# Attention phase: router logits and expert-prefix sums moved to the start of the shared PSUM bank `ps_j`, with the ordering around them revised

A Trainium2 kernel in raw Bass, reviewed for correctness before it was run.

## The reference

~~~python
import numpy as np
import jax
import jax.numpy as jnp
def _softmax(x, axis=-1):
    return jax.nn.softmax(x, axis=axis)
def _gelu(x):
    return jax.nn.gelu(x, approximate=True)
def _silu(x):
    return jax.nn.silu(x)
def _sigmoid(x):
    return jax.nn.sigmoid(x)
def _layernorm(x, axis=-1, eps=1e-05):
    m = jnp.mean(x, axis=axis, keepdims=True)
    v = jnp.var(x, axis=axis, keepdims=True)
    return (x - m) / jnp.sqrt(v + eps)
def _scatter_add(tgt, idx, src, axis=0):
    return tgt.at[idx].add(src)
def _segment_sum(src, seg, n):
    return jax.ops.segment_sum(src, seg, n)
kernel_name = 'mk_early_fusion_d1_tok_img768_r4_d3c0bb'
def setup_inputs(seed: int=0):
    np.random.seed(seed)
    _w = jnp.asarray
    def _rec_inputs():
        import jax
        import jax.numpy as jnp
        _rk = jax.random.key(seed)
        x = -0.000147625 + 0.999875 * jax.random.normal(jax.random.fold_in(_rk, 1), (16, 3, 224, 224), jnp.float32)
        txt = 0.00880239 + 1.14618 * jax.random.normal(jax.random.fold_in(_rk, 2), (16, 128, 192), jnp.float32)
        return (x, txt)
    x, txt = _rec_inputs()
    def _L0_tok_setup():
        import jax, jax.numpy as jnp
        import numpy as np
        P = 16
        def _patchify(x):
            B, C, H, W = x.shape
            gh, gw = (H // P, W // P)
            x = x.reshape(B, C, gh, P, gw, P)
            x = x.transpose(0, 2, 4, 1, 3, 5)
            return x.reshape(B, gh * gw, C * P * P)
        key = jax.random.key(seed)
        k1, k2, k3, k4, k5 = jax.random.split(key, 5)
        B, C, H, W_ = (64, 3, 224, 224)
        D = 192
        Din = P * P * C
        seq = H // P * (W_ // P) + 1
        return {'x': jax.random.normal(k1, (B, C, H, W_), dtype=jnp.float32), 'W': jax.random.normal(k2, (D, Din), dtype=jnp.float32) * 0.02, 'b': jax.random.normal(k3, (D,), dtype=jnp.float32) * 0.02, 'class_token': jax.random.normal(k4, (D,), dtype=jnp.float32), 'pos_emb': jax.random.normal(k5, (seq, D), dtype=jnp.float32)}
    _L0_tok_all = _L0_tok_setup()
    _L0_tok_in = {k: v for k, v in _L0_tok_all.items() if k in ('W', 'b', 'class_token', 'pos_emb')}
    del _L0_tok_all
    def _L0_attn_setup():
        import jax, jax.numpy as jnp
        import numpy as np
        key = jax.random.key(seed)
        k1, k2, k3, k4, k5 = jax.random.split(key, 5)
        B, N, C = (16, 256, 192)
        x = jax.random.normal(k1, (B, N, C), dtype=jnp.float32)
        sc_token = jax.random.normal(k2, (1, 196, C), dtype=jnp.float32) * 0.02
        W_qkv = jax.random.normal(k3, (C, 3 * C), dtype=jnp.float32) * 0.02
        W_proj = jax.random.normal(k4, (C, C), dtype=jnp.float32) * 0.02
        b_proj = jax.random.normal(k5, (C,), dtype=jnp.float32) * 0.02
        return {'x': x, 'sc_token': sc_token, 'W_qkv': W_qkv, 'W_proj': W_proj, 'b_proj': b_proj}
    _L0_attn_all = _L0_attn_setup()
    _L0_attn_in = {k: v for k, v in _L0_attn_all.items() if k in ('sc_token', 'W_qkv', 'W_proj', 'b_proj')}
    del _L0_attn_all
    def _L0_ffn_setup():
        import jax, jax.numpy as jnp
        import numpy as np
        TOP_K = 2
        key = jax.random.key(seed)
        ks = jax.random.split(key, 5)
        B, S, D, H, E = (1, 512, 192, 768, 8)
        x = jax.random.normal(ks[0], (B, S, D), dtype=jnp.float32)
        gate_w = jax.random.normal(ks[1], (E, D), dtype=jnp.float32) * 0.02
        w1 = jax.random.normal(ks[2], (E, D, H), dtype=jnp.float32) * 0.02
        b1 = jnp.zeros((E, H), dtype=jnp.float32)
        w2 = jax.random.normal(ks[3], (E, H, D), dtype=jnp.float32) * 0.02
        b2 = jnp.zeros((E, D), dtype=jnp.float32)
        return {'x': x, 'gate_w': gate_w, 'w1': w1, 'b1': b1, 'w2': w2, 'b2': b2}
    _L0_ffn_all = _L0_ffn_setup()
    _L0_ffn_in = {k: v for k, v in _L0_ffn_all.items() if k in ('gate_w', 'w1', 'b1', 'w2', 'b2')}
    del _L0_ffn_all
    return {'x': x, 'txt': txt, 'L0_tok_W': _L0_tok_in['W'], 'L0_tok_b': _L0_tok_in['b'], 'L0_tok_class_token': _L0_tok_in['class_token'], 'L0_tok_pos_emb': _L0_tok_in['pos_emb'], 'L0_attn_sc_token': _L0_attn_in['sc_token'], 'L0_attn_W_qkv': _L0_attn_in['W_qkv'], 'L0_attn_W_proj': _L0_attn_in['W_proj'], 'L0_attn_b_proj': _L0_attn_in['b_proj'], 'L0_ffn_gate_w': _L0_ffn_in['gate_w'], 'L0_ffn_w1': _L0_ffn_in['w1'], 'L0_ffn_b1': _L0_ffn_in['b1'], 'L0_ffn_w2': _L0_ffn_in['w2'], 'L0_ffn_b2': _L0_ffn_in['b2']}
def reference(x, txt, L0_tok_W, L0_tok_b, L0_tok_class_token, L0_tok_pos_emb, L0_attn_sc_token, L0_attn_W_qkv, L0_attn_W_proj, L0_attn_b_proj, L0_ffn_gate_w, L0_ffn_w1, L0_ffn_b1, L0_ffn_w2, L0_ffn_b2):
    import jax
    import jax.numpy as jnp
    def _L0_tok_ref(x, W, b, class_token, pos_emb):
        import jax, jax.numpy as jnp
        import numpy as np
        P = 16
        def _patchify(x):
            B, C, H, W = x.shape
            gh, gw = (H // P, W // P)
            x = x.reshape(B, C, gh, P, gw, P)
            x = x.transpose(0, 2, 4, 1, 3, 5)
            return x.reshape(B, gh * gw, C * P * P)
        B = x.shape[0]
        patches = _patchify(x)
        tok = jnp.einsum('bnd,ed->bne', patches, W) + b
        cls = jnp.broadcast_to(class_token, (B, 1, class_token.shape[0]))
        emb = jnp.concatenate([cls, tok], axis=1)
        return emb + pos_emb[None, :, :]
    def _L0_attn_ref(x, sc_token, W_qkv, W_proj, b_proj):
        import jax, jax.numpy as jnp
        import numpy as np
        B, N, C = x.shape
        H = 12
        Dh = C // H
        scale = Dh ** (-0.5)
        xt = jnp.concatenate([x, jnp.broadcast_to(sc_token, (B,) + sc_token.shape[1:])], axis=1)
        N1 = xt.shape[1]
        qkv = (xt @ W_qkv).reshape(B, N1, 3, H, Dh)
        q = qkv[:, :, 0].transpose(0, 2, 1, 3)
        k = qkv[:, :, 1].transpose(0, 2, 1, 3)
        v = qkv[:, :, 2].transpose(0, 2, 1, 3)
        attn = jax.nn.softmax(jnp.einsum('bhqd,bhkd->bhqk', q, k) * scale, axis=-1)
        out = jnp.einsum('bhqk,bhkd->bhqd', attn, v)
        out = out.transpose(0, 2, 1, 3).reshape(B, N1, C)
        out = out[:, :N, :]
        return out @ W_proj + b_proj
    def _L0_ffn_ref(x, gate_w, w1, b1, w2, b2):
        import jax, jax.numpy as jnp
        import numpy as np
        TOP_K = 2
        B, S, D = x.shape
        E, _, H = w1.shape
        T = B * S
        K = TOP_K
        xf = x.reshape(T, D)
        logits = xf @ gate_w.T
        probs = jax.nn.softmax(logits, axis=-1)
        top_w, top_i = jax.lax.top_k(probs, K)
        top_w = top_w / (jnp.sum(top_w, axis=-1, keepdims=True) + 1e-09)
        flat_e = top_i.reshape(-1)
        flat_w = top_w.reshape(-1)
        tok_idx = jnp.repeat(jnp.arange(T), K)
        order = jnp.argsort(flat_e)
        se = flat_e[order]
        pt = tok_idx[order]
        pw = flat_w[order]
        counts = jax.ops.segment_sum(jnp.ones(T * K, jnp.int32), se, num_segments=E)
        starts = jnp.concatenate([jnp.zeros((1,), jnp.int32), jnp.cumsum(counts)[:-1]])
        pos = jnp.arange(T * K) - starts[se]
        cap = T * K
        padded = jnp.zeros((E, cap, D), x.dtype).at[se, pos].set(xf[pt])
        hidden = jax.nn.gelu(jnp.einsum('ecd,edh->ech', padded, w1) + b1[:, None, :], approximate=False)
        out = jnp.einsum('ech,ehd->ecd', hidden, w2) + b2[:, None, :]
        expert_out = out[se, pos] * pw[:, None]
        final = jnp.zeros((T, D), x.dtype).at[pt].add(expert_out)
        return final.reshape(B, S, D)
    h = _L0_tok_ref(x, L0_tok_W, L0_tok_b, L0_tok_class_token, L0_tok_pos_emb)
    h = jnp.concatenate([h, txt], axis=1)
    h = h + _L0_attn_ref(_layernorm(h, axis=-1), L0_attn_sc_token, L0_attn_W_qkv, L0_attn_W_proj, L0_attn_b_proj)
    h = h + _L0_ffn_ref(_layernorm(h, axis=-1), L0_ffn_gate_w, L0_ffn_w1, L0_ffn_b1, L0_ffn_w2, L0_ffn_b2)
    return h
_drawn_inputs = setup_inputs
def setup_inputs(seed=0):
    import zlib
    import numpy as np
    out = dict(_drawn_inputs(seed))
    spreads = {'L0_ffn_b1': (0.0, 1.174), 'L0_ffn_b2': (0.0, 0.38)}
    factors = {'L0_tok_b': 3.659,
     'L0_attn_sc_token': 64.0,
     'L0_attn_W_qkv': 8.0,
     'L0_attn_W_proj': 8.0,
     'L0_attn_b_proj': 9.663,
     'L0_ffn_w1': 2.998}
    for name, (base, spread) in spreads.items():
        noise = np.random.default_rng([zlib.crc32(name.encode()), seed]).standard_normal(out[name].shape)
        drawn = base * np.exp(spread * noise) if base else spread * noise
        out[name] = jnp.asarray(drawn.astype(out[name].dtype))
    for name, factor in factors.items():
        out[name] = (out[name] * factor).astype(out[name].dtype)
    return out
~~~

## The kernel before

This version failed with a data race:

~~~text
PsumBankConflict: PSUM bank conflict (core 0): PE WRITE(ps_j) and the earlier DVE READ(ps_j) both use PSUM bank 7, partitions 0-31, and nothing orders them: the earlier instruction is DVE instruction #277 and engine PE is only synchronized with DVE instructions through #275. Two engines may not access one 2048-byte PSUM bank within the same 32-partition quadrant at the same time, reads included and whether or not their bytes overlap (here partitions 0-127 on DVE and 0-127 on PE): the bank is one single-ported RAM per partition and the hardware does not arbitrate. On trn2 the NEFF runs to completion and NRT reports TRAINIUM_NC_ERROR_TYPE_PSUM_COLLISION (NRT_EXEC_COMPLETED_WITH_ERR, code 1004), a colliding read can return corrupted data and a colliding Activation or DVE write is mostly dropped; measured for every pairing of a PE write, an Activation read or write and a DVE read or write in one block, clean across quadrants and across banks. Order the two with a semaphore wait, or put them on different banks. (neuron-cc's scheduler fences such pairs, in a pass concourse does not run; Tile serializes the accesses to each PSUM bank.)
Prior Instruction I-6362 : DVE TensorTensor wait:S[base_step]>=R[DVE_tmp_6359] out=[dt.float32@base_set+8:[[32, 128], [1, 8]]] in=[dt.float32@ps_j_set+408:[[512, 128], [1, 8]], dt.float32@base_set:[[32, 128], [1, 8]]] op=AluOpType.add  update:S[base_step]++1
[cut]
~~~

Parts that the change does not touch are left out, as marked.

~~~python
import concourse.bass as bass
from concourse import mybir
from contextlib import ExitStack
import numpy as np
F32 = mybir.dt.float32
F32R = mybir.dt.float32r
I32 = mybir.dt.int32
U32 = mybir.dt.uint32
ALU = mybir.AluOpType
ACT = mybir.ActivationFunctionType
AX = mybir.AxisListType
B, CH, IMG, P = 16, 3, 224, 16
G = IMG // P
D, H, DH = 192, 12, 16
TXT = 128
SC = 196
NPATCH = G * G
N = NPATCH + 1 + TXT
NP = N + 1
ROWS = [NPATCH // 2, NPATCH // 2 + 1, TXT]
FIRST = [0, ROWS[0], ROWS[0] + ROWS[1]]
NT = 3
SCR = SC // 2
KD = D // 2
HG = 4
NG = H // HG
KC5 = NT + 2
PX = 8
E, HID, TOPK = 8, 768, 2
T = B * N
BLK = 256
NBLK = (T * TOPK + E * (BLK - 1)) // BLK
REG = T + BLK
XROWS = E * REG + BLK
ROW = D + 1
SCALE = float(DH) ** -0.5
LN_EPS = 1e-5
SKIP = 1 << 20
KMAX, KEXP = 126, 128
QK_SLOTS = (11, 12, 13, 14)
UNITS = [23, 25, 26, 27, 29, 30, 31, 32, 33, 35, 37, 38, 39, 41, 42, 43, 44, 46]
# ... lines 42 to 47 left out
def hold(eng):
    eng.nop(nofuse=True)
def unit_at(i, s):
    for b, slot in ((i + 1, s + 30), (i + 2, s)):
# ... lines 52 to 67 left out
def build(nc, x, txt, tok_w, tok_b, cls, pos, sc_tok, w_qkv, w_proj, b_proj, gate_w, w1, b1, w2, b2, out, stop=None):
    eq_d = nc.dram_tensor("eq_d", [2, 2, 2, H, DH, NP], F32, kind="Internal").ap()
    em_d = nc.dram_tensor("em_d", [2, 2, H, NP], F32, kind="Internal").ap()
    ec_d = nc.dram_tensor("ec_d", [2, H, DH, SC], F32, kind="Internal").ap()
    xs_d = nc.dram_tensor("xs_d", [XROWS, ROW], F32, kind="Internal").ap()
    ys_d = nc.dram_tensor("ys_d", [TOPK * T, D], F32, kind="Internal").ap()
    keep = ExitStack()
    sb = lambda st, name, shape, dt=F32: st.enter_context(nc.sbuf_tensor(name, shape, dt))
    pb = lambda st, name, shape: st.enter_context(nc.psum_tensor(name, shape, F32))
    sem = lambda st, name: st.enter_context(nc.semaphore(name))
    with keep:
        hs = sb(keep, "hs", [128, B, NT, D])
        gw = sb(keep, "gw", [128, B, NT, TOPK])
        ident = sb(keep, "ident", [128, 128])
        base = sb(keep, "base", [128, NT + 1, E])
        attend = ExitStack()
        with attend:
# ... lines 85 to 88 left out
            gt = sb(attend, "gt", [KD, 2, E])
            ut = sb(attend, "ut", [128, 128])
            ones = sb(attend, "ones", [128, 128])
            iota8 = sb(attend, "iota8", [128, E])
            halfneg = sb(attend, "halfneg", [128, NT])
# ... lines 94 to 126 left out
def setup(nc, sb, pb, sem, t):
    hs, ident, base = t["hs"], t["ident"], t["base"]
    wp, posb, wqkv, wpj, gt, ut, ones = (t[k] for k in "wp posb wqkv wpj gt ut ones".split())
    iota8, halfneg, ids, qs, ko, kc, va, vc, xt = (t[k] for k in "iota8 halfneg ids qs ko kc va vc xt".split())
    x, ec_d = t["x"], t["ec_d"]
    with ExitStack() as st:
# ... lines 133 to 146 left out
        JOBS = PX + 1 + 2 + 2 + 2
# ... lines 148 to 181 left out
        def _(pool):
            pool.memset(ident[:, :], 0.0).then_inc(zeroed, 1)
            pool.memset(ut[:, :], 0.0).then_inc(zeroed, 1)
            pool.wait_ge(zeroed, 2)
            pool.affine_select(out=ident[:, :], in_=ident[:, :], compare_op=ALU.not_equal, fill=1.0, base=0,
                               pattern=[[-1, 128]], channel_multiplier=1).then_inc(made, 1)
            pool.affine_select(out=ut[:, :], in_=ut[:, :], compare_op=ALU.is_ge, fill=1.0, base=0,
                               pattern=[[-1, 128]], channel_multiplier=1).then_inc(made, 1)
            pool.iota(iota8[:, :], pattern=[[1, E]], base=0, channel_multiplier=0,
                      allow_small_or_imprecise_dtypes=True).then_inc(made, 1)
            pool.iota(base[:, 0, :], pattern=[[REG, E]], base=0, channel_multiplier=0,
                      allow_small_or_imprecise_dtypes=True).then_inc(made, 1)
            for tile in range(NT):
                pool.iota(ids[:, tile, :], pattern=[[T, TOPK]], base=FIRST[tile], channel_multiplier=1,
                          allow_small_or_imprecise_dtypes=True).then_inc(made, 1)
            pool.memset(halfneg[:, :], -0.5).then_inc(made, 1)
            for p in range(2):
# ... lines 199 to 295 left out
def attention(nc, sb, pb, sem, t):
    hs, gw, ident, base = t["hs"], t["gw"], t["ident"], t["base"]
    wp, posb, wqkv, wpj, gt, ut, ones = (t[k] for k in "wp posb wqkv wpj gt ut ones".split())
    iota8, halfneg, ids, qs, ko, kc, va, vc, xt, img = (t[k] for k in "iota8 halfneg ids qs ko kc va vc xt img".split())
    x, eq_d, em_d, xs_d = t["x"], t["eq_d"], t["em_d"], t["xs_d"]
    with ExitStack() as st:
        xh = sb(st, "xh", [128, NT, D])
        qp = sb(st, "qp", [KD, 2, 2, 2, NP], F32R)
        pt = sb(st, "pt", [128, 3, HG, N])
        ots = sb(st, "ots", [128, N])
        rec = sb(st, "rec", [128, NT, HG])
        on = sb(st, "on", [128, NT, D])
        o2t = sb(st, "o2t", [KD + 1, 2, N])
        mxp = sb(st, "mxp", [128, NT * H, 2])
        negm = sb(st, "negm", [128, NT, H])
        negm2 = sb(st, "negm2", [128, NT, 2, H])
        mr = sb(st, "mr", [2 * H, NP], F32R)
        xa = sb(st, "xa", [128, NT, TOPK, ROW])
        x2t = sb(st, "x2t", [KD, 2, N])
        st1 = sb(st, "st1", [128, NT, 6])
        mv1 = sb(st, "mv1", [128, NT, 2])
        rs1 = sb(st, "rs1", [128, NT])
        st2 = sb(st, "st2", [128, NT, 6])
        mv2 = sb(st, "mv2", [128, NT, 2])
        rs2 = sb(st, "rs2", [128, NT])
        top = sb(st, "top", [128, NT, E])
        topi = sb(st, "topi", [128, NT, E], U32)
        topf = sb(st, "topf", [128, NT, TOPK])
        msk = sb(st, "msk", [128, NT, TOPK, E])
        both = sb(st, "both", [128, NT, E])
        ex = sb(st, "ex", [128, NT, E])
        zsum = sb(st, "zsum", [128, NT])
        den = sb(st, "den", [128, NT])
        place = sb(st, "place", [128, NT, E])
        pick = sb(st, "pick", [128, NT, TOPK, E])
        slotf = sb(st, "slotf", [128, NT, TOPK])
        slot = sb(st, "slot", [128, NT, TOPK], I32)
        ps_s = [pb(st, f"ps_s{i}", [128, 512]) for i in range(3)]
        ps_m = [pb(st, f"ps_m{i}", [128, 512]) for i in range(3)]
        ps_o = pb(st, "ps_o", [128, 512])
        ps_j = pb(st, "ps_j", [128, 512])
        ps_lg = ps_j[:, NT * 128:]
        S = {}
        for n in """img_in patch_done patch_used ln1_stat ln1_mv ln1_eps ln1_rstd xh_done xt_done xt_copied
                    qk_done qk_hi qk_split eq_out q_in k_in v_done v_copied
                    mx_filled mx_read mx_comb m_split mt_done mt_copied em_out m_in
                    st_filled exp_done pv_done ot_copied ot_turned rec_done on_done on_turned o2_copied
                    proj_done h2_done ln2_stat ln2_mv ln2_eps ln2_rstd xa_done xa_copied ids_next x2t_done x2t_copied
                    logit_done top_done topi_done topf_done msk_done both_done prefix_done base_step place_done
                    pick_done slotf_done slot_done ex_sub ex_done z_done den_a den_done rden_done gw_done
                    sent cleared""".split():
            S[n] = sem(st, n)
        g_in = [[sem(st, f"{n}_in{g}") for g in range(NG)] for n in "qk"]
        block = st.enter_context(nc.Block())
        @block.sync
        def _(sp):
            def load_image(b):
                for h in range(2):
                    for c in range(CH):
                        src = x[b, c].rearrange("(g y) w -> y g w", y=P)
                        r = h * CH * P + c * P
                        sp.dma_start(img[r:r + P, :, 0:IMG - PX * h], src[:, :, PX * h:IMG]).then_inc(S["img_in"], 16)
            def expand(b, par, g):
                hh = slice(HG * g, HG * g + HG)
                for qk, dst, order in ((0, qs[par], (0, 0, 1)), (1, ko[par], (0, 1, 0))):
                    for s, hl in enumerate(order):
                        sp.dma_start(dst[DH * s:DH * s + DH, hh, :].bitcast(F32),
                                     eq_d[par, qk, hl, hh].rearrange("h d n -> d h n")).then_inc(g_in[qk][g], 16)
            def step(i, par):
                if isinstance(i, int) and i == -2:
                    load_image(0)
                if has(i + 3):
                    wait(sp, S["patch_done"], i + 3)
                    hold(sp)
                    load_image(i + 3)
                if has(i + 2):
                    wait(sp, S["qk_split"], 4 * (i + 2) + 4)
                    hold(sp)
                    for g in range(NG):
# ... lines 375 to 387 left out
                if has(i + 1):
                    wait(sp, S["mt_copied"], i + 2)
                    hold(sp)
                    sp.dma_start(em_d[1 - par].rearrange("l h n -> (l h) n"), mr[:, :].bitcast(F32)).then_inc(S["em_out"], 16)
# ... lines 392 to 437 left out
        def _(act):
            def step(i, par):
                for s in range(30):
# ... lines 441 to 456 left out
                    if s in (9, 10) and has(i + 2):
                        c = s - 9
                        wait(act, S["xt_done"], 2 * (i + 2) + c + 1)
                        act.activation(xt[par][:, c, 0:N], ps_j[0:KD, 0:N], ACT.Copy).then_inc(S["xt_copied"], 1)
                    if s in (7, 8) and has(i - 1):
                        c = s - 7
                        wait(act, S["on_turned"], 2 * (i - 1) + c + 1)
                        wait(act, S["proj_done"], 2 * (i - 1))
                        act.activation(o2t[0:KD, c, :], ps_j[0:KD, 0:N], ACT.Copy).then_inc(S["o2_copied"], 1)
                    if s == 19 and has(i + 1):
                        b = i + 1
                        wait(act, S["mt_done"], b + 1)
                        wait(act, S["em_out"], 16 * b)
                        act.activation(mr[:, 0:N], ps_j[0:2 * H, 0:N], ACT.Copy).then_inc(S["mt_copied"], 1)
                    if s in (20, 21) and has(i - 1):
                        c = s - 20
                        wait(act, S["x2t_done"], 2 * (i - 1) + c + 1)
                        wait(act, S["logit_done"], i - 1)
                        act.activation(x2t[:, c, :], ps_j[0:KD, 0:N], ACT.Copy).then_inc(S["x2t_copied"], 1)
                    if s in QK_SLOTS and has(i + 2):
                        j = QK_SLOTS.index(s)
                        wait(act, S["qk_done"], 4 * (i + 2) + j + 1)
                        wait(act, S["eq_out"], 64 * (i + 2))
                        act.activation(qp[:, j // 2, 0, j % 2, :], ps_j[0:KD, 0:NP], ACT.Copy).then_inc(S["qk_hi"], 1)
                    if s == 24 and has(i - 1):
                        wait(act, S["ex_sub"], i)
                        act.activation(ex[:, :, :], ex[:, :, :], ACT.Exp).then_inc(S["ex_done"], 1)
                    if s in (26, 27) and has(i + 1):
                        vp = va[1 - par]
                        wait(act, S["v_done"], 2 * (i + 1) + s - 25)
                        for tile in (0, 1) if s == 26 else (2,):
                            r = ROWS[tile]
                            a = tile % 2
                            act.activation(vp[0:r, tile, :, 0:DH],
                                           ps_j[0:r, a * D:(a + 1) * D].rearrange("p (h d) -> p h d", h=H),
                                           ACT.Copy).then_inc(S["v_copied"], 1)
            run_steps(act, step)
        @block.tensor
        def _(pe):
            def patches(i, tile, lo, hi_):
                for p in range(lo, hi_):
                    last = pe.matmul(ps_j[0:ROWS[0], tile * D:(tile + 1) * D],
                                     img[:, 7 * tile:7 * tile + 7, :].rearrange("k g (w q) -> k q (g w)", q=P)[:, p],
                                     wp[:, p, :], start=p == 0, stop=p == PX - 1)
                return last
            def turn(i, src, c, done):
                for tile in range(NT):
                    r = ROWS[tile]
                    last = pe.transpose(ps_j[0:KD, FIRST[tile]:FIRST[tile] + r], src(tile, r, c), ident[0:r, 0:r])
                last.then_inc(done, 1)
            def turn_outputs(b, g):
                pe.wait_ge(S["ot_copied"], 3 * b + g + 1)
                for tile in range(NT):
                    last = pe.transpose(ps_j[:, 128 * tile:128 * tile + 128], ots[:, FIRST[tile]:FIRST[tile] + 128],
                                        ident[:, :])
                last.then_inc(S["ot_turned"], 1)
            def values(i, tiles, par):
                for tile in tiles:
                    r = ROWS[tile]
                    for kd in range(2):
                        last = pe.matmul(ps_j[0:r, (tile % 2) * D:(tile % 2 + 1) * D],
                                         xt[1 - par][:, kd, FIRST[tile]:FIRST[tile] + r], wqkv[:, kd, 2 * D:3 * D],
                                         start=kd == 0, stop=kd == 1)
# ... lines 520 to 534 left out
            def maxima(b, par, unit, fills):
# ... lines 536 to 540 left out
                for f in fills:
# ... lines 542 to 544 left out
                    for e in ((f,) if f < 2 else (0, 1)):
                        h = HG * g + 2 * pr + e
                        q = qs[par][0:KMAX, h, FIRST[tile]:FIRST[tile] + r]
                        if f < 2:
                            last = pe.matmul(bank[0:r, 0:NP], q, ko[par][0:KMAX, h, :], start=True, stop=True)
                        else:
                            last = pe.matmul(bank[0:r, e * SC:(e + 1) * SC], q, kc[0:KMAX, h, :], start=True, stop=True)
                    last.then_inc(S["mx_filled"], 1)
            def step(i, par):
                for s in range(30):
                    u, pr = s // 2, s % 2
                    if has(i):
# ... lines 557 to 560 left out
                        for e in range(2):
# ... lines 562 to 564 left out
                            k = ko[par][:, h, FIRST[kcn]:FIRST[kcn] + r] if kcn < NT else \
                                kc[:, h, (kcn - NT) * SCR:(kcn - NT + 1) * SCR]
                            pe.matmul(ps_s[n % 3][0:r, 0:NP], k, qs[par][:, h, :], start=True, stop=True)\
                                .then_inc(S["st_filled"], 1)
                    unit = unit_at(i, s)
# ... lines 570 to 590 left out
                    if s in (16, 17) and has(i - 1):
                        if s == 16:
                            pe.wait_ge(S["o2_copied"], 2 * i)
                            wait_nearest(pe, [(i, S["on_done"], 3 * i + 1), (i + 2, S["qk_split"], 4 * (i + 3))])
                        else:
                            pe.wait_ge(S["h2_done"], 3 * i - 1)
                        for tile in (0, 1) if s == 16 else (2,):
                            rr = ROWS[tile]
                            for kd in range(2):
                                last = pe.matmul(ps_j[0:rr, (tile % 2) * D:(tile % 2 + 1) * D],
                                                 o2t[0:KD + kd, kd, FIRST[tile]:FIRST[tile] + rr],
                                                 wpj[0:KD + kd, kd, :], start=kd == 0, stop=kd == 1)
                        last.then_inc(S["proj_done"], 1)
                    if s in (9, 10) and has(i + 2):
                        c = s - 9
                        if c == 0:
                            pe.wait_ge(S["xh_done"], 3 * (i + 2) + 3)
                            wait_nearest(pe, [(i - 1, S["o2_copied"], 2 * i), (i + 2, S["patch_used"], i + 3)])
                        else:
                            pe.wait_ge(S["xt_copied"], 2 * (i + 2) + 1)
                        turn(i, lambda tile, r, c: xh[0:r, tile, c * KD:(c + 1) * KD], c, S["xt_done"])
                    if s in (20, 21) and has(i - 1):
                        c = s - 20
                        if c == 0:
                            pe.wait_ge(S["xa_done"], 3 * i)
                            wait_nearest(pe, [(i + 1, S["mt_copied"], i + 2), (i - 1, S["h2_done"], 3 * i)])
                        else:
                            pe.wait_ge(S["x2t_copied"], 2 * (i - 1) + 1)
                        turn(i, lambda tile, r, c: xa[0:r, tile, 0, c * KD:(c + 1) * KD], c, S["x2t_done"])
                    if s == 15 and has(i):
                        wait_nearest(pe, [(i + 2, S["qk_split"], 4 * (i + 3)), (i - 1, S["o2_copied"], 2 * i)])
                        turn_outputs(i, 0)
                    if s == 22 and has(i - 1):
                        pe.wait_ge(S["x2t_copied"], 2 * (i - 1) + 2)
                        for tile in range(NT):
                            rr = ROWS[tile]
                            for kd in range(2):
                                last = pe.matmul(ps_lg[0:rr, tile * E:(tile + 1) * E],
                                                 x2t[:, kd, FIRST[tile]:FIRST[tile] + rr], gt[:, kd, :],
                                                 start=kd == 0, stop=kd == 1)
                        last.then_inc(S["logit_done"], 1)
                    if s in QK_SLOTS and has(i + 2):
                        j = QK_SLOTS.index(s)
                        if j == 0:
                            pe.wait_ge(S["xt_copied"], 2 * (i + 2) + 2)
                        else:
                            pe.wait_ge(S["qk_split"], 4 * (i + 2) + j)
                        for kd in range(2):
                            last = pe.matmul(ps_j[0:KD, 0:NP],
                                             wqkv[:, kd, (j // 2) * D + (j % 2) * KD:(j // 2) * D + (j % 2 + 1) * KD],
                                             xt[par][:, kd, :], start=kd == 0, stop=kd == 1)
                        last.then_inc(S["qk_done"], 1)
                    if s == 24 and has(i - 1):
                        pe.wait_ge(S["both_done"], i)
                        m = both[:, :, :].rearrange("p t e -> p (t e)")
                        pe.matmul(ps_lg[:, 0:NT * E], ut[:, :], m, start=True, stop=True)
                        pe.matmul(ps_lg[:, NT * E:2 * NT * E], ones[:, :], m, start=True, stop=True)\
                            .then_inc(S["prefix_done"], 1)
                    if s == 19 and has(i + 1):
                        pe.wait_ge(S["m_split"], 2 * (i + 2))
                        wait_nearest(pe, [(i - 1, S["h2_done"], 3 * i), (i, S["on_done"], 3 * i + 1),
                                          (i + 2, S["qk_split"], 4 * (i + 3))])
                        for tile in range(NT):
                            rr = ROWS[tile]
                            last = pe.transpose(ps_j[0:2 * H, FIRST[tile]:FIRST[tile] + rr],
                                                negm2[0:rr, tile, :, :].rearrange("p l h -> p (l h)"), ident[0:rr, 0:rr])
                        last.then_inc(S["mt_done"], 1)
                    if s == 25 and has(i):
                        wait_nearest(pe, [(i - 1, S["x2t_copied"], 2 * i), (i + 1, S["mt_copied"], i + 2),
                                          (i, S["on_done"], 3 * i + 1)])
                        turn_outputs(i, 1)
                    if s in (26, 27) and has(i + 1):
                        if s == 26:
                            wait_nearest(pe, [(i, S["on_done"], 3 * i + 2), (i + 1, S["mt_copied"], i + 2)])
                        else:
                            pe.wait_ge(S["v_copied"], 3 * (i + 1) + 2)
                        values(i, (0, 1) if s == 26 else (2,), par)
                    if pr == 1:
                        if u < 2:
                            if has(i - 1):
                                with_values(i - 1, 1 - par, 13 + u)
                        elif has(i):
                            with_values(i, par, u - 2)
                    if unit:
                        maxima(unit[0], par if s in UNITS else 1 - par, unit[1], (2,))
            run_steps(pe, step)
        @block.vector
        def _(dve):
            def stats(b, src, stt, mv, s_stat, s_mv):
                hold(dve)
                for tile in range(NT):
                    r = ROWS[tile]
                    dve.bn_stats(stt[0:r, tile, :], src[0:r, b, tile, :]).then_inc(s_stat, 1)
                for tile in range(NT):
                    r = ROWS[tile]
                    wait(dve, s_stat, 3 * b + tile + 1)
                    hold(dve)
                    dve.bn_aggr(mv[0:r, tile, :], stt[0:r, tile, :]).then_inc(s_mv, 1)
            def maxima(b, unit, fills):
                g, tile, pr = unit // 6, unit % 6 // 2, unit % 2
                r = ROWS[tile]
                if unit == 0 and 0 in fills:
                    wait(dve, S["mx_comb"], b)
                for f in fills:
                    n = 3 * unit + f
                    c = tile * H + HG * g + 2 * pr
                    wait(dve, S["mx_filled"], 54 * b + n + 1)
                    if f < 2:
                        dve.tensor_reduce(mxp[0:r, c + f:c + f + 1, 0], ps_m[n % 3][0:r, 0:N], AX.X, ALU.max)\
                            .then_inc(S["mx_read"], 1)
                    else:
                        dve.tensor_reduce(mxp[0:r, c:c + 2, 1],
                                          ps_m[n % 3][0:r, 0:2 * SC].rearrange("p (e n) -> p e n", e=2),
                                          AX.X, ALU.max).then_inc(S["mx_read"], 1)
            def norm_outputs(b, g):
                o = ps_j[:, 0:NT * 128].rearrange("p (t h c) -> p t h c", t=NT, h=HG)
                wait(dve, S["ot_turned"], 3 * b + g + 1)
                dve.reciprocal(rec[:, :, :], o[:, :, :, DH]).then_inc(S["rec_done"], 1)
# ... lines 709 to 715 left out
            def step(i, par):
                for s in range(30):
# ... lines 718 to 720 left out
                    if s == 4 and has(i + 2):
                        b = i + 2
                        wait(dve, S["patch_done"], b + 1)
                        dve.tensor_tensor(hs[0:ROWS[0], b, 0:2, :],
                                          ps_j[0:ROWS[0], 0:2 * D].rearrange("p (a d) -> p a d", a=2),
                                          posb[0:ROWS[0], :, :], ALU.add).then_inc(S["patch_used"], 1)
                        wait(dve, S["patch_used"], b + 1)
# ... lines 728 to 731 left out
                    if s == 17 and has(i + 1):
                        b = i + 1
                        wait(dve, S["mx_read"], 54 * b + 54)
                        wait(dve, S["mt_done"], b)
                        dve.tensor_reduce(negm[:, :, :].rearrange("p t h -> p (t h)"), mxp[:, :, :], AX.X, ALU.max,
                                          negate=True).then_inc(S["mx_comb"], 1)
                        wait(dve, S["mx_comb"], b + 1)
                        dve.tensor_copy(negm2[:, :, 0, :].bitcast(F32R), negm[:, :, :]).then_inc(S["m_split"], 1)
                        wait(dve, S["m_split"], 2 * b + 1)
                        dve.tensor_tensor(negm2[:, :, 1, :].bitcast(F32R), negm[:, :, :], negm2[:, :, 0, :],
                                          ALU.subtract).then_inc(S["m_split"], 1)
                    if s in (16, 17) and has(i - 1):
                        b = i - 1
                        wait(dve, S["proj_done"], 2 * b + s - 15)
                        for tile in (0, 1) if s == 16 else (2,):
                            r = ROWS[tile]
                            dve.tensor_tensor(hs[0:r, b, tile, :], ps_j[0:r, (tile % 2) * D:(tile % 2 + 1) * D],
                                              hs[0:r, b, tile, :], ALU.add).then_inc(S["h2_done"], 1)
                        if s == 17:
                            wait(dve, S["h2_done"], 3 * b + 3)
                            wait(dve, S["ln2_rstd"], b)
                            stats(b, hs, st2, mv2, S["ln2_stat"], S["ln2_mv"])
                    if s == 6 and has(i + 2):
                        b = i + 2
                        wait(dve, S["ln1_rstd"], b + 1)
                        wait(dve, S["xt_done"], 2 * b)
                        for tile in range(NT):
                            r = ROWS[tile]
                            dve.tensor_scalar(xh[0:r, tile, :], hs[0:r, b, tile, :], mv1[0:r, tile, 0:1],
                                              rs1[0:r, tile:tile + 1], ALU.subtract, ALU.mult).then_inc(S["xh_done"], 1)
                    if s == 19 and has(i - 1):
                        b = i - 1
                        wait(dve, S["ln2_rstd"], b + 1)
                        wait(dve, S["sent"], 96 * b)
                        wait(dve, S["x2t_done"], 2 * b)
                        for tile in range(NT):
                            r = ROWS[tile]
                            dve.tensor_scalar(xa[0:r, tile, 0, 0:D], hs[0:r, b, tile, :], mv2[0:r, tile, 0:1],
                                              rs2[0:r, tile:tile + 1], ALU.subtract, ALU.mult).then_inc(S["xa_done"], 1)
                    if s == 15 and has(i):
                        norm_outputs(i, 0)
                    if s == 22 and has(i - 1):
                        b = i - 1
                        wait(dve, S["logit_done"], b + 1)
                        hold(dve)
                        for tile in range(NT):
                            r = ROWS[tile]
                            dve.max(top[0:r, tile, :], ps_lg[0:r, tile * E:(tile + 1) * E]).then_inc(S["top_done"], 1)
                        for tile in range(NT):
                            r = ROWS[tile]
                            wait(dve, S["top_done"], 3 * b + tile + 1)
                            hold(dve)
                            dve.max_index(topi[0:r, tile, :], top[0:r, tile, :], ps_lg[0:r, tile * E:(tile + 1) * E])\
                                .then_inc(S["topi_done"], 1)
                        wait(dve, S["topi_done"], 3 * b + 3)
                        dve.tensor_copy(topf[:, :, :], topi[:, :, 0:TOPK]).then_inc(S["topf_done"], 1)
                        wait(dve, S["topf_done"], b + 1)
                        full = [128, NT, TOPK, E]
                        dve.tensor_tensor(msk[:, :, :, :], iota8[:, :].unsqueeze(1).unsqueeze(1).broadcast_to(full),
                                          topf[:, :, :].unsqueeze(3).broadcast_to(full), ALU.is_equal)\
                            .then_inc(S["msk_done"], 1)
                        wait(dve, S["msk_done"], b + 1)
                        dve.tensor_tensor(both[:, :, :], msk[:, :, 0, :], msk[:, :, 1, :], ALU.add)\
                            .then_inc(S["both_done"], 1)
                        dve.tensor_tensor(ex[:, :, :], top[:, :, :], top[:, :, 0:1].broadcast_to([128, NT, E]),
                                          ALU.subtract).then_inc(S["ex_sub"], 1)
                    if s in QK_SLOTS and has(i + 2):
                        j = QK_SLOTS.index(s)
                        wait(dve, S["qk_hi"], 4 * (i + 2) + j + 1)
                        dve.tensor_tensor(qp[:, j // 2, 1, j % 2, :], ps_j[0:KD, 0:NP],
                                          qp[:, j // 2, 0, j % 2, :].bitcast(F32), ALU.subtract)\
                            .then_inc(S["qk_split"], 1)
                    if s == 24 and has(i - 1):
                        b = i - 1
                        wait(dve, S["prefix_done"], b + 1)
                        for tile in range(NT):
                            wait(dve, S["base_step"], 4 * b + tile)
                            dve.tensor_tensor(base[:, tile + 1, :], ps_lg[:, (NT + tile) * E:(NT + tile + 1) * E],
                                              base[:, tile, :], ALU.add).then_inc(S["base_step"], 1)
                        wait(dve, S["base_step"], 4 * b + NT)
                        dve.tensor_tensor(place[:, :, :], ps_lg[:, 0:NT * E].rearrange("p (t e) -> p t e", t=NT),
                                          base[:, 0:NT, :], ALU.add).then_inc(S["place_done"], 1)
                        wait(dve, S["place_done"], b + 1)
                        dve.tensor_copy(base[:, 0, :], base[:, NT, :]).then_inc(S["base_step"], 1)
                        dve.tensor_tensor(pick[:, :, :, :], msk[:, :, :, :],
                                          place[:, :, :].unsqueeze(2).broadcast_to([128, NT, TOPK, E]), ALU.mult)\
                            .then_inc(S["pick_done"], 1)
                        wait(dve, S["pick_done"], b + 1)
                        dve.tensor_reduce(slotf[:, :, :], pick[:, :, :, :], AX.X, ALU.add).then_inc(S["slotf_done"], 1)
                        wait(dve, S["slotf_done"], b + 1)
                        wait(dve, S["sent"], 96 * b)
                        dve.tensor_copy(slot[:, :, :], slotf[:, :, :]).then_inc(S["slot_done"], 1)
                    if s == 28 and has(i - 1):
                        b = i - 1
                        wait(dve, S["ex_done"], b + 1)
                        dve.tensor_reduce(zsum[:, :], ex[:, :, :], AX.X, ALU.add).then_inc(S["z_done"], 1)
                        wait(dve, S["z_done"], b + 1)
                        dve.scalar_tensor_tensor(out=den[:, :], in0=zsum[:, :], scalar=1e-9, in1=ex[:, :, 1],
                                                 op0=ALU.mult, op1=ALU.add).then_inc(S["den_a"], 1)
                        wait(dve, S["den_a"], b + 1)
                        dve.tensor_tensor(den[:, :], den[:, :], ex[:, :, 0], ALU.add).then_inc(S["den_done"], 1)
                        wait(dve, S["den_done"], b + 1)
                        dve.reciprocal(den[:, :], den[:, :]).then_inc(S["rden_done"], 1)
                        wait(dve, S["rden_done"], b + 1)
                        dve.tensor_tensor(gw[:, b, :, :], ex[:, :, 0:TOPK],
                                          den[:, :].unsqueeze(2).broadcast_to([128, NT, TOPK]), ALU.mult)\
                            .then_inc(S["gw_done"], 1)
                    if s == 25 and has(i):
                        norm_outputs(i, 1)
                    if unit:
                        maxima(unit[0], unit[1], (2,))
            dve.memset(mxp[:, :, :], 0.0).then_inc(S["cleared"], 1)
            dve.memset(topi[:, :, :], 99).then_inc(S["cleared"], 1)
            dve.memset(top[:, :, :], 0.0).then_inc(S["cleared"], 1)
            dve.memset(mv1[:, :, :], 1.0).then_inc(S["cleared"], 1)
            dve.memset(mv2[:, :, :], 1.0).then_inc(S["cleared"], 1)
            dve.memset(mr[:, N:NP].bitcast(F32), 0.0).then_inc(S["cleared"], 1)
            dve.memset(ones[:, :], 1.0).then_inc(S["cleared"], 1)
            dve.memset(o2t[KD:KD + 1, :, :], 1.0).then_inc(S["cleared"], 1)
            dve.wait_ge(S["cleared"], 8)
            run_steps(dve, step)
            dve.wait_ge(S["gw_done"], B)
def routing(nc, sb, pb, sem, t):
    base, xs_d, table = t["base"], t["xs_d"], t["table"]
    with ExitStack() as st:
        zrow = sb(st, "zrow", [128, 2, ROW])
# ... lines 858 to 871 left out
        def _(pool):
            pool.memset(zrow[:, :, 0:D], 0.0).then_inc(made, 1)
            pool.iota(zrow[:, :, D:ROW].bitcast(I32), pattern=[[0, 2], [0, 1]], base=SKIP,
                      channel_multiplier=0).then_inc(made, 1)
            pool.iota(start[:, :], pattern=[[REG, E]], base=0, channel_multiplier=0,
                      allow_small_or_imprecise_dtypes=True).then_inc(made, 1)
            pool.iota(iblk[:, :], pattern=[[1, NBLK]], base=0, channel_multiplier=0,
                      allow_small_or_imprecise_dtypes=True).then_inc(made, 1)
        @block.vector
        def _(dve):
            dve.wait_ge(made, 4)
            dve.tensor_copy(nexti[:, :], base[0:1, 0, :]).then_inc(ready, 1)
            dve.tensor_tensor(count[:, :], base[0:1, 0, :], start[:, :], ALU.subtract).then_inc(chain, 1)
            dve.wait_ge(chain, 1)
            dve.tensor_scalar(counti[:, :], count[:, :], float(BLK - 1), None, ALU.add).then_inc(chain, 1)
# ... lines 887 to 926 left out
def experts(nc, sb, pb, sem, t):
    ident, xs_d, ys_d, table = t["ident"], t["xs_d"], t["ys_d"], t["table"]
    HC = HID // 128
    RING = 4
# ... lines 931 to 1074 left out
def combine(nc, sb, pb, sem, t):
    hs, gw, ys_d, out = t["hs"], t["gw"], t["ys_d"], t["out"]
    BUF = 4
# ... lines 1078 to 1117 left out
_INS = ['x', 'txt', 'L0_tok_W', 'L0_tok_b', 'L0_tok_class_token', 'L0_tok_pos_emb', 'L0_attn_sc_token', 'L0_attn_W_qkv',
        'L0_attn_W_proj', 'L0_attn_b_proj', 'L0_ffn_gate_w', 'L0_ffn_w1', 'L0_ffn_b1', 'L0_ffn_w2', 'L0_ffn_b2']
def kernel(**inputs):
# ... lines 1121 to 1126 left out
    for name in _INS:
        a = _np.ascontiguousarray(inputs[name])
        arrays[f"in_{name}_dram"] = a
        args.append(nc.dram_tensor(f"in_{name}_dram", a.shape, _mybir.dt.from_np(a.dtype), kind="ExternalInput").ap())
    res = nc.dram_tensor("out_0_dram", (B, N, D), _mybir.dt.float32, kind="ExternalOutput").ap()
# ... lines 1132 to 1135 left out
~~~

## The change

The router's logit and prefix matmuls share one PSUM bank with the transposes, projections and value matmuls, so every use of that bank must be ordered across TensorE, VectorE and ScalarE. The change drops the separate `ps_lg` column window and addresses `ps_j` directly from column 0. It also makes the output transpose in slot 25 of a step wait until VectorE has finished reading the prefix sums, so the bank passes from one user to the next as a whole.

~~~diff
--- before.py
+++ after.py
@@ -333,9 +333,8 @@
         ps_s = [pb(st, f"ps_s{i}", [128, 512]) for i in range(3)]
         ps_m = [pb(st, f"ps_m{i}", [128, 512]) for i in range(3)]
         ps_o = pb(st, "ps_o", [128, 512])
         ps_j = pb(st, "ps_j", [128, 512])
-        ps_lg = ps_j[:, NT * 128:]
         S = {}
         for n in """img_in patch_done patch_used ln1_stat ln1_mv ln1_eps ln1_rstd xh_done xt_done xt_copied
                     qk_done qk_hi qk_split eq_out q_in k_in v_done v_copied
                     mx_filled mx_read mx_comb m_split mt_done mt_copied em_out m_in
@@ -624,9 +623,9 @@
                         pe.wait_ge(S["x2t_copied"], 2 * (i - 1) + 2)
                         for tile in range(NT):
                             rr = ROWS[tile]
                             for kd in range(2):
-                                last = pe.matmul(ps_lg[0:rr, tile * E:(tile + 1) * E],
+                                last = pe.matmul(ps_j[0:rr, tile * E:(tile + 1) * E],
                                                  x2t[:, kd, FIRST[tile]:FIRST[tile] + rr], gt[:, kd, :],
                                                  start=kd == 0, stop=kd == 1)
                         last.then_inc(S["logit_done"], 1)
                     if s in QK_SLOTS and has(i + 2):
@@ -642,10 +641,10 @@
                         last.then_inc(S["qk_done"], 1)
                     if s == 24 and has(i - 1):
                         pe.wait_ge(S["both_done"], i)
                         m = both[:, :, :].rearrange("p t e -> p (t e)")
-                        pe.matmul(ps_lg[:, 0:NT * E], ut[:, :], m, start=True, stop=True)
-                        pe.matmul(ps_lg[:, NT * E:2 * NT * E], ones[:, :], m, start=True, stop=True)\
+                        pe.matmul(ps_j[:, 0:NT * E], ut[:, :], m, start=True, stop=True)
+                        pe.matmul(ps_j[:, NT * E:2 * NT * E], ones[:, :], m, start=True, stop=True)\
                             .then_inc(S["prefix_done"], 1)
                     if s == 19 and has(i + 1):
                         pe.wait_ge(S["m_split"], 2 * (i + 2))
                         wait_nearest(pe, [(i - 1, S["h2_done"], 3 * i), (i, S["on_done"], 3 * i + 1),
@@ -655,9 +654,9 @@
                             last = pe.transpose(ps_j[0:2 * H, FIRST[tile]:FIRST[tile] + rr],
                                                 negm2[0:rr, tile, :, :].rearrange("p l h -> p (l h)"), ident[0:rr, 0:rr])
                         last.then_inc(S["mt_done"], 1)
                     if s == 25 and has(i):
-                        wait_nearest(pe, [(i - 1, S["x2t_copied"], 2 * i), (i + 1, S["mt_copied"], i + 2),
+                        wait_nearest(pe, [(i - 1, S["place_done"], i), (i + 1, S["mt_copied"], i + 2),
                                           (i, S["on_done"], 3 * i + 1)])
                         turn_outputs(i, 1)
                     if s in (26, 27) and has(i + 1):
                         if s == 26:
@@ -775,14 +774,14 @@
                         wait(dve, S["logit_done"], b + 1)
                         hold(dve)
                         for tile in range(NT):
                             r = ROWS[tile]
-                            dve.max(top[0:r, tile, :], ps_lg[0:r, tile * E:(tile + 1) * E]).then_inc(S["top_done"], 1)
+                            dve.max(top[0:r, tile, :], ps_j[0:r, tile * E:(tile + 1) * E]).then_inc(S["top_done"], 1)
                         for tile in range(NT):
                             r = ROWS[tile]
                             wait(dve, S["top_done"], 3 * b + tile + 1)
                             hold(dve)
-                            dve.max_index(topi[0:r, tile, :], top[0:r, tile, :], ps_lg[0:r, tile * E:(tile + 1) * E])\
+                            dve.max_index(topi[0:r, tile, :], top[0:r, tile, :], ps_j[0:r, tile * E:(tile + 1) * E])\
                                 .then_inc(S["topi_done"], 1)
                         wait(dve, S["topi_done"], 3 * b + 3)
                         dve.tensor_copy(topf[:, :, :], topi[:, :, 0:TOPK]).then_inc(S["topf_done"], 1)
                         wait(dve, S["topf_done"], b + 1)
@@ -805,12 +804,12 @@
                         b = i - 1
                         wait(dve, S["prefix_done"], b + 1)
                         for tile in range(NT):
                             wait(dve, S["base_step"], 4 * b + tile)
-                            dve.tensor_tensor(base[:, tile + 1, :], ps_lg[:, (NT + tile) * E:(NT + tile + 1) * E],
+                            dve.tensor_tensor(base[:, tile + 1, :], ps_j[:, (NT + tile) * E:(NT + tile + 1) * E],
                                               base[:, tile, :], ALU.add).then_inc(S["base_step"], 1)
                         wait(dve, S["base_step"], 4 * b + NT)
-                        dve.tensor_tensor(place[:, :, :], ps_lg[:, 0:NT * E].rearrange("p (t e) -> p t e", t=NT),
+                        dve.tensor_tensor(place[:, :, :], ps_j[:, 0:NT * E].rearrange("p (t e) -> p t e", t=NT),
                                           base[:, 0:NT, :], ALU.add).then_inc(S["place_done"], 1)
                         wait(dve, S["place_done"], b + 1)
                         dve.tensor_copy(base[:, 0, :], base[:, NT, :]).then_inc(S["base_step"], 1)
                         dve.tensor_tensor(pick[:, :, :, :], msk[:, :, :, :],
~~~

## The check

The check is the build for the chip, then a run in the instruction-level simulator with its race detector on. The run must end, and the outputs must be finite and agree with the reference within bounds. The ways it can end:

A. it passes
B. a data race: two accesses to the same memory (SBUF, PSUM or DRAM) that nothing orders, a PSUM bank conflict among them
C. a semaphore race: a wait that different increments can meet, or an increment or clear that is not ordered with a wait and can change what the wait sees
D. deadlock or hang: instructions wait on each other for ever, whether the build finds the cycle, the simulator stops, or the run times out
E. NaN or inf turns up in an output or on the way
F. wrong values: finite, but they differ from the reference by more than the check allows
G. a read of memory that was never written or still holds another tile's data, or an access out of bounds
H. the build refuses the kernel: no space, an operand or instruction that the hardware rules do not allow, or a check of the builder such as low-precision accumulation
I. the chip stops the program with an error

## The review, before the run

The earlier failure was PE writing `ps_j` in slot 25 while DVE still read the prefix sums of slot 24. The Trainium skill's PSUM page says a collision is judged per bank and 32-partition quadrant, so distinct columns gave no protection. The review follows `ps_j` through one steady step.

**Slot 22, logits.** PE waits `x2t_copied` at `2 * (i - 1) + 2`, so both ScalarE copies of the transposes are finished. The last DVE reads of the bank, the projection adds, were covered at slot 19 or 20 by `h2_done` at `3 * i`. The new columns 0..23 overlap the transposes, but those are already consumed. Safe.

**Slot 24, prefix.** PE waits `both_done` at `i`. DVE reaches `both` only after `topi_done` at `3 * b + 3` and each `top_done`, so all six logit reads have completed. The prefix overwrites the logits in place, as it did inside `ps_lg`. Safe.

**Slot 25, `turn_outputs(i, 1)`.** The first entry is now `(i - 1, S["place_done"], i)`. `place_done` rises once per batch, so after batch i-1 it equals i. DVE issues `place` only after `base_step` reaches `4 * b + NT`, so the three base adds are complete. `place` itself is the last prefix read. The wait therefore covers all four reads, including the `I-6362` read at column 408 named in the report. `place_done` has a single incrementing instruction stream.

**Edges.** At i=0 there is no batch -1, and the list falls to `mt_copied` at 2, the last use of the bank. At i=15 it waits `place_done` at 15, which batch 14 supplies. At i=16 slot 25 does not run, and no later `ps_j` write follows the last prefix in this block.

**Slots 26 and 27, values.** PE waits `on_done` at `3 * i + 2`, then `v_copied` at `3 * (i + 1) + 2`. Two copies precede the second wait, so the counts agree.

**Deadlock.** In slot 25 PE now waits for DVE's slot 24. Before `place`, DVE needs `prefix_done` from PE slot 24, its own `base_step`, and `mx_filled` for units that PE has already filled. At slot 25 the fills of the next maxima unit need only older `mx_read` counts. In slot 24 the `sent` wait comes after `place`. PE's slot 26 already required DVE to pass slot 25, so no new cycle appears.

**Accumulation bits.** Each logit tile runs kd=0 with `start`, then kd=1, before the next tile starts. No other group is open in the bank between slots 22 and 25. The two prefix matmuls are single-shot, so clearing the bank's bits loses nothing.

**Shapes and unwritten data.** Logit reads use `0:r`, matching the rows written. The prefix matmuls write all 128 partitions in columns 0..47. The base adds read columns 24..47 and `place` reads 0..23. Padded rows of `top` and `topi` keep their initial 0 and 99, so they select no expert.

**Leftover names.** All seven visible uses of `ps_lg` are replaced. The omitted code should have no reason to read logits.

**ScalarE against VectorE.** ScalarE's next `ps_j` read is in slot 26 after `v_done`, which follows PE's `on_done` wait. Its previous read ended before the logits began. Safe.

**Other reuse.** `both` is rewritten only after DVE has waited for the previous `prefix_done`. The `base[:, 0, :]` copy advances `base_step` to `4b + 4`, which the next batch's first wait requires. Numerics do not change, as the same products land at other columns.

The place that deserves the least trust is the omitted PE code for the patches and `turn_outputs(i - 1, 2)`, above all its waits in the final steps 14 to 16. The earlier run stopped at a register-valued wait in the loop, most likely at i=1, so the tail and the later phases have no evidence from that run. The visible wait lists carry fallbacks for the tail, except the one in slot 16, whose two entries both drop out at i=16 and leave only the `o2_copied` wait before it. Top-2 routing near ties is a smaller, unchanged risk.

Chances: A 84%, B 5%, C 1%, D 2%, E 1%, F 4%, G 1%, H 1%, I 1%.

Forecast: A.

## The result

The version passed the check.

## Why

**Slot 25, the place of the old race.** The earlier report names a DVE read of `ps_j` at offset 408. That is 384 + 24, so it is the `tile` 0 add into `base`. The PE write in the report covers partitions 0-127. In the code shown the next PE writer of `ps_j` after the prefix matmuls is `turn_outputs(i, 1)`, which writes all 128 partitions.

Its old first wait entry was `(i - 1, S["x2t_copied"], 2 * i)`. Slot 22 had already waited for `2 * (i - 1) + 2` on the same semaphore, which is the same number. The old entry therefore ordered nothing new, and PE was not ordered behind DVE's reads of the prefix.

The new entry is `(i - 1, S["place_done"], i)`. Batch i-1 brings that count to i. Before `place`, DVE waits for `base_step` at `4 * b + NT`, so all three adds are complete, and `place` is itself the last read of the prefix.

Small slips would have broken it. With `i - 1` as the value, the wait is met by the previous batch. With `i + 1`, PE would stand in slot 25 of step i, while the prefix that DVE needs is issued by PE only in slot 24 of step i+1, so it would hang. Waiting for the third `base_step` instead would leave the read by `place` uncovered. None of these was run.

**The column move.** Columns 384 to 431 were disjoint from the transposes. Columns 0 to 47 are not, so an early slot 25 write would now also overwrite sums not yet read. The same wait closes both. The move alone could not have cured the report, which says the bank conflicts "whether or not their bytes overlap". A version with only the wait or only the move was not run.

**Slots 22 and 24.** The logits land on the columns of the second transpose. Its ScalarE copy is complete, because PE waits `x2t_copied` at `2 * (i - 1) + 2`. The prefix overwrites the logits after `both_done` at `i`. DVE issues `both` only behind `topi_done` at `3 * b + 3` and the `top_done` waits, so all six logit reads are finished.

**No new cycle.** PE in slot 25 waits for DVE in slot 24. The visible DVE code before `place` needs nothing that PE issues at or after that wait. Where `has(i + 1)` holds, PE's slot 26 already waited `on_done` at `3 * i + 2`; by its name that count is raised in `norm_outputs(i, 1)`, which DVE issues after its slot 24. The new wait brings that dependence forward by one slot.

**Accumulation.** Each logit tile finishes its `kd` pair before the next tile starts, and both prefix matmuls are single-shot. Clearing the bank's bits therefore interrupts no sum left open in the code shown; the calls of `patches` are left out.

**What is not settled.** The bodies of `wait_nearest` and `has`, the patch matmuls' waits and the call of `turn_outputs` for the third group are left out. Only the pass speaks for them. The cut report does not print the PE instruction, so slot 25 is identified by code order and partition range. Why the columns were moved at all is not shown.

## On a chip

No chip run is shown. The Trainium skill's PSUM page says a collision ends with status 1004 and mostly wrong data for a colliding reader; by the code, the slot 25 accesses are now ordered by semaphore on any timing. No run shown evaluates ScalarE's activation tables on a chip, so how close chip values stay to the reference, top-2 choices near a tie included, is open.

## The review in hindsight

The forecast was right. The deciding step was the slot 25 paragraph: it showed that "`place` itself is the last prefix read" and that the `base_step` wait in front of it brings in the three adds, including the read at column 408 from the report. It also matched the count, `place_done` equal to i after batch i-1.

The deadlock paragraph was also sound, since it listed what DVE needs before `place`. Its comparison with the wait that slot 26 already had would not have been enough alone, because the new wait stands one slot earlier.

One point was left unsaid. The old entry `2 * i` repeats slot 22's `2 * (i - 1) + 2`, which explains why the earlier version had no order there at all. The review named the overlap of the logits with the slot 20 and 21 transposes, but it did not state that the column move also adds a byte overlap of the prefix sums with the slot 25 transposes, which makes the new wait necessary for the data as well as for the bank. Neither omission affects the verdict. Its doubt about the left-out patch and third-group code was fair, and the pass answers it only as a whole.

## What to carry to other kernels

When several engines share a PSUM bank, list its users in code order and check that each new access, a read as well as a write, is ordered behind the earlier accesses by every other engine; separate columns do not help, as the earlier report shows. Compare each such wait with the ones the same engine has already passed, because a repeated value on the same semaphore orders nothing new, unless the semaphore is reset or lowered in between. Choose a semaphore raised by the final read, and, where another engine made some of the earlier reads, check that its engine waited for those before that one. When a wait is added, check also that nothing needed to satisfy it is issued by the waiting engine further on.
